# A change to a kernel

A Trainium2 kernel in raw Bass. Each change is traced through the code before it is run; then its result is given, and at the end why.

## The inputs

From the reference program:

~~~python
kernel_name = 'mk_sandwich_d2_jaxref_r8_ec12b3'
~~~

The reference program's inputs, by name, type and shape:

~~~text
L0_attn_x: float32 [4, 512, 256]
L0_attn_rms_w: float32 [256]
L0_attn_wq: float32 [256, 256]
L0_attn_bq: float32 [256]
L0_attn_wk: float32 [256, 256]
L0_attn_bk: float32 [256]
L0_attn_wv: float32 [256, 256]
L0_attn_bv: float32 [256]
L0_attn_wo: float32 [256, 256]
L0_attn_bo: float32 [256]
L0_ffn_Wg: float32 [256, 8]
L0_ffn_w1: float32 [8, 256, 1024]
L0_ffn_w2: float32 [8, 1024, 256]
L1_attn_W_qkv: float32 [768, 256]
L1_attn_W_proj: float32 [256, 256]
L1_ffn_gate_w: float32 [8, 256]
L1_ffn_w_gate: float32 [8, 128, 256]
L1_ffn_w_up: float32 [8, 128, 256]
L1_ffn_w_down: float32 [8, 256, 128]
L1_ffn_sh_gate: float32 [256, 256]
L1_ffn_sh_up: float32 [256, 256]
L1_ffn_sh_down: float32 [256, 256]
L1_ffn_se_gate_w: float32 [1, 256]
~~~

## The kernel

This version passes the check below. Parts that the changes do not touch are left out, as marked.

~~~python
from contextlib import ExitStack
import numpy as np
import concourse.bass as bass
from concourse import mybir
F32 = mybir.dt.float32
BF16 = mybir.dt.bfloat16
F32R = mybir.dt.float32r
I32 = mybir.dt.int32
U32 = mybir.dt.uint32
ALU = mybir.AluOpType
ACT = mybir.ActivationFunctionType
AX_X = mybir.AxisListType.X
P = 128
BATCH, SEQ, D = 4, 512, 256
HEADS, HD = 16, 16
KC = D // P
TPB = SEQ // P
TILES = BATCH * TPB
# ... lines 19 to 26 left out
CLEAR = TPB
E0, FF, CAP = 8, 1024, 640
FC = FF // P
CT = CAP // P
SLOTS = E0 * CAP
# ... lines 32 to 36 left out
def keep_busy(nc, ps, ident, cols, count):
    for _ in range(count):
        nc.tensor.matmul(ps[:, 0:SEQ], ident[:, :], cols, start=True, stop=True)
# ... lines 40 to 42 left out
class Joining:
    def __init__(self, nc, ctx, keep, tag, then_stats=True, shift=None):
        self.nc, self.keep, self.then_stats, self.shift = nc, keep, then_stats, shift
        sb = lambda n, shape: ctx.enter_context(nc.sbuf_tensor(f"{tag}_{n}", shape, F32))
        sem = lambda n: ctx.enter_context(nc.semaphore(f"{tag}_{n}"))
# ... lines 48 to 51 left out
        self.gate, self.minus_half = keep["gate"], keep["minus_half"]
# ... lines 53 to 73 left out
        sub = self.keep["sub"]
# ... lines 75 to 93 left out
        x, sub = self.keep["x"], self.keep["sub"]
# ... lines 95 to 128 left out
STACKS = 3
EARLY = {"qk": [P, KC, 4, P], "rms_w": [P, KC], "bias": [P, 4], "rot1": [P, SEQ], "rot2": [P, SEQ]}
SECOND = {"v": [P, KC, D], "bias_v": [P, KC], "bias_o": [P, D], "o": [P, KC, D], "g": [P, KC, E0]}
DEEP = 2 * TPB
# ... lines 133 to 177 left out
        T = (b - 1) * GROUPS
# ... lines 179 to 192 left out
        T = (b + 1) * GROUPS
# ... lines 194 to 197 left out
    last = BATCH - 1
    first = [("yt", 0, 0), ("yt", 0, 1)] + [("pr", 0, j) for j in project_order(rope)]
    values = [("v", 0, 0), ("v", 0, 1)]
    first = first + values if rope else first[:4] + values + first[4:]
# ... lines 202 to 220 left out
        T, at = start[name]
# ... lines 222 to 225 left out
def attention_phase(nc, keep, w, layer, route, w1=None, w2=None, early=None, stacks=None, wide=None, first=None):
    wide = wide or []
    rope = layer == 0
    scale = 2 * float(HD) ** -0.5 if rope else float(D) ** -0.5
    DIMS = HD // 2 if rope else HD
    PER_TILE = LEAD // (3 * DIMS)
    Q_TILES = HPG // PER_TILE
    TILE_HEADS = P // DIMS
    PT = 2 * HEADS // TILE_HEADS
    x, sub, mean, rstd, rin = keep["x"], keep["sub"], keep["mean"], keep["rstd"], keep["rin"]
    ident, identb, mask_q, minus_half = keep["ident"], keep["identb"], keep["mask_q"], keep["minus_half"]
# ... lines 237 to 240 left out
    with ExitStack() as ctx:
        def sb(name, shape, dt=F32):
            return ctx.enter_context(nc.sbuf_tensor(f"a{layer}_{name}", shape, dt))
        def psum(name, shape, dt=F32):
            return ctx.enter_context(nc.psum_tensor(f"a{layer}_{name}", shape, dt))
        def sem(name):
            held_sems.append(nc.alloc_semaphore(name=f"a{layer}_{name}"))
            return held_sems[-1]
# ... lines 249 to 292 left out
        gates, get_at = route["gates"], route["get_at"]
        if rope:
# ... lines 295 to 304 left out
            before, ones = sb("before", [P, P], BF16), sb("ones", [P, P], BF16)
            picked, rank, fits = sb("picked", [P, 2, TILES, E0]), sb("rank", [P, 2, TILES]), sb("fits", [P, 2, TILES])
            slot, far, put_at = sb("slot", [P, 2, TILES]), sb("far", [P, 2, TILES]), first["put_at"]
            slot_both, slot_e0 = sb("slot_both", [P, 2, TPB]), sb("slot_e0", [P, TPB])
            spare = [k[:, :, :].rearrange("p k n -> p (k n)") for k in k_st]
            chip_rows = [[[spare[b][:, (k * TPB + i) * D:(k * TPB + i + 1) * D] for i in range(TPB)] for k in range(2)]
                         for b in range(2)]
# ... lines 312 to 318 stand in the diff
            n_chain, n_var_ready, n_root = [[sem(f"{n}{i}") for i in range(2)] for n in ("n_chain", "n_var_ready", "n_root")]
            N_TILES = (slice(TPB, 2 * TPB), slice(2 * TPB, TILES))
# ... lines 321 to 323 left out
            slots_ready, scattered = sem("slots_ready"), first["scattered"]
        else:
            rows2 = [sb(f"rows2_{i}", [P, 2, D]) for i in range(DEEP)]
            c_stats, c_moments = sb("c_stats", [P, TPB, 6]), sb("c_moments", [P, 2, TPB, 2])
            c_var, c_inv = sb("c_var", [P, 2, TPB]), sb("c_inv", [P, TPB])
            gathered = [sem(f"gathered{i}") for i in range(DEEP)]
            scaled_done, summed, c_joined = sem("scaled_done"), sem("summed"), sem("c_joined")
            c_stats_done, c_moments_done, c_var_ready, c_root = [
                [sem(f"{n}{i}") for i in range(2)] for n in ("c_stats_done", "c_moments_done", "c_var_ready", "c_root")]
# ... lines 333 to 345 left out
        def tile(a, n):
            return a[:, n, :]
# ... lines 348 to 351 left out
        def _(sp):
# ... lines 353 to 360 left out
            def store_pieces(b, at):
                j = ORDER[at]
                sp.wait_ge(hi_done, b * PT + (at + 1))
                rows = slice(0, 2) if j < PT // 2 else slice(0, 3, 2)
# ... lines 365 to 370 left out
            def load_stacks(t):
# ... lines 372 to 376 left out
                for which in range(2):
                    if g % SHARED == 0:
                        sp.wait_ge(pieces_out[which], 16 * b * PT + 32 * (g // SHARED + 1))
                    for h in range(HPG):
                        tile_no, at = divmod(g * HPG + h, TILE_HEADS)
                        rows = slice(h % PER_TILE * 3 * DIMS, (h % PER_TILE + 1) * 3 * DIMS)
                        dst = (q_st[t % STACKS][rows, h // PER_TILE, :], k_st[t % STACKS][rows, h, :])[which]
                        src = scratch[b % 2, which * (PT // 2) + tile_no].rearrange("r (d h) s -> r d h s", h=TILE_HEADS)
                        sp.dma_start(dst.bitcast(F32), src[:, :, at, :].rearrange("r d s -> (r d) s"))\
                          .then_inc(first_keys[h] if t == 0 and which == 1 else stacked[t % STACKS], 16)
# ... lines 387 to 393 stand in the diff
            if wide:
                load_wide(0)
# ... lines 396 to 400 left out
            for t in range(1, STACKS):
                load_stacks(t)
            for T in range(STEPS):
# ... lines 404 to 411 stand in the diff
                    sp.dma_start(w2["raw"][:, :, :], w["w2"][0].rearrange("(c p) d -> p c d", p=P)).then_inc(second_in, 16)
                if g in (1, 2) and b + 1 < BATCH:
                    for at in range(PT):
                        if (at == PT - 1) == (g == 2):
                            store_pieces(b + 1, at)
# ... lines 417 to 422 stand in the diff
                  .then_inc(keep["first_rows"], 16)
        @block.gpsimd
        def _(pool):
            def normalise(b, i):
                n = b * TPB + i
                if i == 0 and rope:
                    pool.wait_ge(n_chain[min(b, 2) - 1], 3)
                    pool.wait_ge(n_root[min(b, 2) - 1], 1)
# ... lines 431 to 437 stand in the diff
                pool.wait_ge(exps, t * PROBS + (4, 8, 8, 10)[n])
                blocks = (probs[:, 0:4, 0:P], probs[:, 4:8, 0:P], probs[:, 4:8, 3 * P:SEQ],
                          probs[:, 8:10, :].rearrange("p k (h n) -> p (k h) n", h=2)[:, :, 0:P])[n]
                nc.gpsimd.affine_select(out=blocks, in_=blocks, compare_op=ALU.is_ge, fill=0.0, base=0,
                                        pattern=[[0, HPG], [1, P]], channel_multiplier=-1).then_inc(masked, 1)
            def turn(b, which):
                pool.wait_ge(rotated, b * 4 + 2 * which + 2)
                nc.gpsimd.tensor_tensor(part[which][:, 0, :], part[which][:, 0, :], part[which][:, 1, :],
                                        ALU.add).then_inc(turned, 1)
# ... lines 447 to 468 left out
            def route_tables():
                nc.gpsimd.iota(numbers[:, :], [[1, E0]], base=0, channel_multiplier=0,
                               allow_small_or_imprecise_dtypes=True).then_inc(route_consts, 1)
# ... lines 472 to 478 left out
            def residual(b, half):
                pool.wait_ge(scaled_rows, b * TPB + 2 * half + 2)
                rows = resid[b % 2][:, 2 * half:2 * half + 2, :]
# ... lines 482 to 488 left out
            def scatter(n, choices=(0, 1)):
# ... lines 490 to 492 left out
                for k in choices:
                    nc.gpsimd.indirect_dma_start(
                        out=w["dispatched"][:, :], out_offset=bass.IndirectOffsetOnAxis(ap=put_at[:, k, n:n + 1], axis=0),
                        in_=sub[:, n, :], in_offset=None, bounds_check=SLOTS - 1, oob_is_err=False).then_inc(scattered, 16)
            def slot_columns():
                emptied(pool, ("out", 2, 1))
                nc.gpsimd.iota(columns.rearrange("p (t n) -> p t n", t=CT), [[1, CT], [CT, P]], base=0, channel_multiplier=0,
                               allow_small_or_imprecise_dtypes=True).then_inc(columns_ready, 1)
            def rows_lower(b, i):
                pool.wait_ge(rows_hi, (b - 2) * TPB + i + 1)
# ... lines 503 to 512 stand in the diff
                        bounds_check=SLOTS - 1, oob_is_err=False).then_inc(gathered[n % DEEP], 16)
            def combine_root(which, b):
                pool.wait_ge(c_var_ready[which], b + 1)
                out = (c_inv[:, :], rstd[:, b * TPB:(b + 1) * TPB])[which]
                nc.gpsimd.tensor_tensor(out, c_var[:, which, :], minus_half[:, :].to_broadcast([P, TPB]),
                                        ALU.pow).then_inc(c_root[which], 1)
            if rope:
# ... lines 520 to 526 left out
                    normalise(1, i)
                first_root(0, 1)
                first_root(1, 1)
# ... lines 530 to 538 stand in the diff
                    gather(n)
                combine_root(0, 1)
                combine_root(1, 1)
# ... lines 542 to 604 left out
        def _(act):
# ... lines 606 to 655 left out
            def scaled(b, i):
# ... lines 657 to 663 left out
                nc.scalar.activation(resid[b % 2][:, i, :], tile(x, n), ACT.Identity,
                                     scale=rstd[:, n:n + 1]).then_inc(scaled_rows, 1)
# ... lines 666 to 671 left out
            def rows_upper(i):
                act.wait_ge(ry_ready, 2 * TPB + i + 1)
                nc.scalar.copy(chip_rows[0][0][i], tile(sub, 2 * TPB + i)).then_inc(rows_hi, 1)
            def rows_of_last(i):
                n = (BATCH - 1) * TPB + i
                act.wait_ge(bias_ready, 1)
                nc.scalar.activation(chip_rows[1][0][i], tile(x, n), ACT.Identity, bias=row_bias[:, i:i + 1],
                                     scale=rstd[:, n:n + 1]).then_inc(rows_hi, 1)
# ... lines 680 to 686 stand in the diff
                kind, b, n = name
                if kind == "yt":
                    y_evac(b, n)
                elif kind == "rt":
                    route_evac(b, n)
                elif kind == "pr" and not rope:
# ... lines 693 to 705 left out
            def clear_stack(i):
                nc.scalar.copy(k_st[i][0:LEAD, :, :],
                               keep["level"][0:LEAD, 0:1].unsqueeze(1).to_broadcast([LEAD, HPG, SEQ])).then_inc(cleared_rows, 1)
                put_ones(i)
# ... lines 710 to 712 left out
            def clear_values(count):
                for b in range(2):
                    for i in range(TPB):
                        nc.scalar.copy(v[:, b, i, :, HD:VW], level(0, v[:, b, i, :, HD:VW])).then_inc(v_zeroed, 1)
                act.wait_ge(v_zeroed, count)
                for b in range(2):
                    last = nc.scalar.copy(v[:, b, :, :, HD:HD + 1].rearrange("p i h c -> p i (h c)"),
                                          level(1, v[:, b, :, :, HD:HD + 1].rearrange("p i h c -> p i (h c)")))
                last.then_inc(v_ready, 1)
            if not rope:
# ... lines 723 to 730 stand in the diff
                y_evac(0, c)
            if rope:
                put_ones(1)
                clear_stack(2)
# ... lines 735 to 740 left out
            for i in range(2):
                v_evac(0, i)
# ... lines 743 to 748 stand in the diff
                b, g = divmod(T, GROUPS)
                for s in range(MAXES):
# ... lines 751 to 755 left out
                    if prob_at(T, s):
# ... lines 757 to 760 left out
                        nc.scalar.activation(probs[:, k, :], ps_b[k % B_BANKS][:, :], ACT.Exp,
                                             scale=scale).then_inc(exps, 1)
# ... lines 763 to 806 left out
        def _(pe):
# ... lines 808 to 944 left out
            def first_of_memory():
                pe.wait_ge(keep["first_rows"], 16)
                for c in range(KC):
                    for t in range(CT):
                        for a, z in ((t * P, min(t * P + P, HALF)), (max(t * P, HALF), t * P + P)):
                            if a < z:
# ... lines 951 to 957 stand in the diff
                    pe.wait_ge(hot_e0, 2 * n + half + 1)
                    for c in range(KC):
                        for k, ready in ((0, rows_hi), (1, rows_lo)):
# ... lines 961 to 967 stand in the diff
                pe.wait_ge(weights_in, 16 * 3)
            def fill_whole(name):
# ... lines 970 to 993 left out
            turn_identity(nc, ps_b[1], ident, 30 if rope else 14)
            def late_turns(T, s):
# ... lines 996 to 1002 stand in the diff
                    if T < STEPS:
                        if s == 0:
                            if not rope and T < STACKS:
# ... lines 1006 to 1008 left out
                            pe.wait_ge(stacked[T % STACKS], 16 * HPG * (2 * (T // STACKS + 1) - (T % STACKS == 0)))
# ... lines 1010 to 1032 left out
            for name in FINAL:
                if rope and name in FINAL_TURNS:
                    if name == ("ot", BATCH - 1, 0):
                        pe.wait_ge(exps, STEPS * PROBS)
# ... lines 1037 to 1047 stand in the diff
        def _(dve):
            def first_rows():
                for i in range(TPB):
                    nc.vector.tensor_scalar(tile(sub, i), tile(x, i), mean[:, i:i + 1], (rin if rope else rstd)[:, i:i + 1],
                                            ALU.subtract, ALU.mult).then_inc(y_first, 1)
            def small_constants():
                nc.vector.tensor_copy(identr[:, :], ident[:, :]).then_inc(identr_ready, 1)
# ... lines 1055 to 1169 left out
            def after(ins):
                links[0] += 1
                ins.then_inc(chain, 1)
                dve.wait_ge(chain, links[0])
# ... lines 1174 to 1241 left out
            def last_bias():
                at = slice((BATCH - 1) * TPB, TILES)
                dve.wait_ge(x_root, BATCH)
                nc.vector.scalar_tensor_tensor(row_bias[:, :], mean[:, at], -1.0, rstd[:, at], ALU.mult,
                                               ALU.mult).then_inc(bias_ready, 1)
            def weigh(b):
                at = slice(b * TPB, (b + 1) * TPB)
                dve.wait_ge(exp_done, (b + 1) * TPB)
                after(nc.vector.tensor_reduce(total[:, at], expd[:, at, 0:E0], AX_X, ALU.add))
                after(nc.vector.reciprocal(inv_total[:, at], total[:, at]))
                nc.vector.tensor_tensor(gates[:, 0, at], expd[:, at, E0], inv_total[:, at], ALU.mult)
                after(nc.vector.tensor_tensor(gates[:, 1, at], expd[:, at, E0 + 1], inv_total[:, at], ALU.mult))
# ... lines 1254 to 1259 stand in the diff
                        dve.wait_ge(keep["x_loaded"][n // TPB], 16)
                    last = nc.vector.bn_stats(n_stats[:, n, :], tile(x, n))
                return last
            def first_variance(r):
# ... lines 1264 to 1269 left out
                nc.vector.tensor_scalar(n_rms[:, at], n_moments[:, at, 1], 1.0 + EPS, EPS * EPS, ALU.mult,
                                        ALU.add).then_inc(n_var_ready[r], 1)
                nc.vector.tensor_scalar(n_var[:, at], n_moments[:, at, 1], EPS, None, ALU.add).then_inc(n_var_ready[r], 1)
                nc.vector.tensor_copy(mean[:, at], n_moments[:, at, 0]).then_inc(n_chain[r], 1)
# ... lines 1274 to 1280 stand in the diff
                nc.vector.scalar_tensor_tensor(tile(sub, n), rows2[n % DEEP][:, 1, :], gates[:, 1, n:n + 1],
                                               rows2[n % DEEP][:, 0, :], ALU.mult, ALU.add).then_inc(summed, 1)
                dve.wait_ge(summed, n + 1)
                nc.vector.bn_stats(c_stats[:, i, :], tile(sub, n)).then_inc(c_stats_done[0], 1)
            def combine_variance(which, b):
                dve.wait_ge(c_stats_done[which], (b + 1) * TPB)
                for i in range(TPB):
                    last = nc.vector.bn_aggr(c_moments[:, which, i, :], c_stats[:, i, :])
                last.then_inc(c_moments_done[which], 1)
                dve.wait_ge(c_moments_done[which], b + 1)
                if which == 1:
                    nc.vector.tensor_copy(mean[:, b * TPB:(b + 1) * TPB], c_moments[:, 1, :, 0])
                nc.vector.tensor_scalar(c_var[:, which, :], c_moments[:, which, :, 1], EPS, None,
                                        ALU.add).then_inc(c_var_ready[which], 1)
# ... lines 1295 to 1305 left out
            def evac(name):
                kind, b, n = name
# ... lines 1308 to 1323 left out
            if rope:
# ... lines 1325 to 1335 left out
                turn_first()
                lower_first()
# ... lines 1338 to 1347 stand in the diff
                    combine_stats(0, i)
                combine_variance(1, 0)
# ... lines 1350 to 1366 left out
            for T in range(STEPS + 2):
                b, g = divmod(T, GROUPS)
                for s in range(MAXES):
# ... lines 1370 to 1404 left out
                        choose_at((T - 13) // 2 + (T == 14))
                    if rope and (T, s) in ((13, 8), (16, 2), (17, 10)):
# ... lines 1407 to 1412 stand in the diff
                        if (T, s) == (2, 0):
                            combine_sum(2, 3)
                        if (T, s) == (2, 1):
                            combine_variance(0, 2)
# ... lines 1417 to 1463 left out
def setup_phase(nc, keep, x_in, early, stacks, w):
    x, ident, identb = keep["x"], keep["ident"], keep["identb"]
    with ExitStack() as ctx:
        filled, built = ctx.enter_context(nc.semaphore("filled")), ctx.enter_context(nc.semaphore("built"))
# ... lines 1468 to 1509 left out
def norm_phase(nc, keep, stacks, x_in, early, w):
    x, mean, rstd, rin = keep["x"], keep["mean"], keep["rstd"], keep["rin"]
    lo, hi = 0, TPB
    with ExitStack() as ctx:
        def sb(n, shape, dt=F32):
            return ctx.enter_context(nc.sbuf_tensor(f"norm_{n}", shape, dt))
        def sem(n):
            return ctx.enter_context(nc.semaphore(f"norm_{n}"))
# ... lines 1518 to 1553 left out
        def _(dve):
            done = [0]
            def after(ins):
                done[0] += 1
                ins.then_inc(chain, 1)
                dve.wait_ge(chain, done[0])
# ... lines 1560 to 1572 left out
def keep_all(nc, ctx):
    def sb(name, shape, dt=F32):
        return ctx.enter_context(nc.sbuf_tensor(f"kept_{name}", shape, dt))
    return {"x": sb("x", [P, XT, D]), "sub": sb("sub", [P, XT, D]), "mean": sb("mean", [P, XT]),
# ... lines 1577 to 1579 left out
            "gate": ctx.enter_context(nc.semaphore("gate"))}
# ... lines 1581 to 1585 left out
    cos, sin = np.cos(ang), np.sin(ang)
    return (np.where(even, cos, sin).astype(np.float32), np.where(even, -sin, cos).astype(np.float32))
def head_columns(a, dims, heads):
# ... lines 1589 to 1595 stand in the diff
    U_FILLS, T_FILLS, O_FILLS = 2 * FC, -(-KC * CT // 4), CT
    U_BANKS, T_BANKS, O_BANKS = 4, 2, 2
    W2_AT = 5
    with ExitStack() as ctx:
        def sb(n, shape, dt=F32):
            return ctx.enter_context(nc.sbuf_tensor(f"exp_{n}", shape, dt))
        def sem(n):
            return ctx.enter_context(nc.semaphore(f"exp_{n}"))
        def banks(n, count):
            return [ctx.enter_context(nc.psum_tensor(f"exp_ps_{n}{i}", [P, SEQ], F32)) for i in range(count)]
        rows = [w1["rows"], sb("rows1", [P, CT, D])]
        x_t = [sb(f"x_t_{n}", [P, KC * CAP], F32R) for n in ("hi", "lo")]
        h = [sb(f"h_{n}", [P, FC, CAP], F32R) for n in ("hi", "lo")]
# ... lines 1609 to 1614 stand in the diff
        u_full, u_hi, u_free = sem("u_full"), sem("u_hi"), sem("u_free")
        t_full, t_hi, t_free = sem("t_full"), sem("t_hi"), sem("t_free")
        o_full, o_free = sem("o_full"), sem("o_free")
        w1_hi_ready, w2_hi_ready = sem("w1_hi_ready"), sem("w2_hi_ready")
        w1_ready, w2_ready = sem("w1_ready"), sem("w2_ready")
        gate = keep["gate"]
        dispatched, results = w["dispatched"], w["results"]
# ... lines 1622 to 1632 left out
        def store(sp, it, p):
            held(sp, gate, o_free, fills(it, p, O_FILLS, O_FILLS + O_BANKS))
            sp.dma_start(results[bass.ds((it * PAIR + p) * CAP, CAP), :].rearrange(
                "(p t) d -> p (t d)", t=CT), out[p][:, :]).then_inc(stored[p], 16)
        block = ctx.enter_context(nc.Block())
        @block.sync
        def _(sp):
            for p in range(PAIR):
                sp.sem_inc(stored[p], 16)
            sp.sem_inc(w2_in, 16)
# ... lines 1643 to 1648 stand in the diff
            with sp.Fori(0, E0 // PAIR - 1) as it:
                for p in range(PAIR):
                    e = it * PAIR + p
                    held(sp, gate, w2_ready, e + 1)
                    load_weights(sp, "w2", w2, w2_in, e + 1)
                    held(sp, gate, t_full, fills(it, p, T_FILLS, 2 * T_FILLS))
                    load_rows(sp, e + 3, 1 - p)
                    held(sp, gate, w1_ready, e + 2)
                    load_weights(sp, "w1", w1, w1_in, e + 2)
                    store(sp, it, p)
            sp.wait_ge(w2_ready, E0 - 1)
            load_weights(sp, "w2", w2, w2_in, E0 - 1)
# ... lines 1661 to 1666 stand in the diff
                sp.dma_start(results[(E0 - 1) * CAP:E0 * CAP, :].rearrange("(p t) d -> p (t d)", t=CT)[:, cols],
                             out[PAIR - 1][:, cols]).then_inc(stored[PAIR - 1], 16)
            sp.wait_ge(stored[0], 16 * (E0 // PAIR + 1))
            sp.wait_ge(stored[PAIR - 1], 16 * (E0 // PAIR + O_FILLS))
# ... lines 1671 to 1676 stand in the diff
                    nc.gpsimd.indirect_dma_start(
                        out=dispatched[:, :], out_offset=bass.IndirectOffsetOnAxis(ap=first["put_at"][:, k, n:n + 1], axis=0),
                        in_=keep["sub"][:, n, :], in_offset=None, bounds_check=SLOTS - 1,
                        oob_is_err=False).then_inc(first["scattered"], 16)
            def lower(of, hi_ready, count, ready):
                held(pool, gate, hi_ready, count)
                nc.gpsimd.tensor_tensor(of["lo"][:, :, :], of["raw"][:, :, :], of["hi"][:, :, :].bitcast(F32),
                                        ALU.subtract).then_inc(ready, 1)
            with pool.Fori(0, E0 // PAIR) as it:
# ... lines 1686 to 1691 stand in the diff
                src, dst = t_block(n)
                act.wait_ge(t_full, fills(it, p, T_FILLS, n + 1))
                nc.scalar.copy(x_t[0][:, dst], ps_t[(p * T_FILLS + n) % T_BANKS][:, src]).then_inc(t_hi, 1)
            def upper(of, loaded, count, ready):
                act.wait_ge(loaded, count)
                nc.scalar.copy(of["hi"][:, :, :], of["raw"][:, :, :]).then_inc(ready, 1)
            for r in FIRST:
                nc.scalar.copy(x_t[0][:, r * HALF:(r + 1) * HALF], ps_u[r][:, 0:HALF]).then_inc(first_hi, 1)
            act.sem_inc(t_hi, T_FILLS)
            with act.Fori(0, E0 // PAIR) as it:
                for p in range(PAIR):
                    for n in range(U_FILLS):
                        f, half = divmod(n, 2)
                        act.wait_ge(u_full, fills(it, p, U_FILLS, n + 1))
                        nc.scalar.activation(h[0][:, f, half * HALF:(half + 1) * HALF],
                                             ps_u[n % U_BANKS][:, 0:HALF], ACT.Relu).then_inc(u_hi, 1)
                        if n == W2_AT:
                            upper(w2, w2_in, it * 32 + 16 * (p + 1), w2_hi_ready)
                    t_upper(it, p + 1, 0)
# ... lines 1711 to 1716 stand in the diff
            dve.sem_inc(t_free, T_BANKS)
            dve.sem_inc(o_free, O_BANKS)
            def t_lower(it, p, n):
                src, dst = t_block(n)
                dve.wait_ge(t_hi, fills(it, p, T_FILLS, n + 1))
                nc.vector.tensor_tensor(x_t[1][:, dst], ps_t[(p * T_FILLS + n) % T_BANKS][:, src],
                                        x_t[0][:, dst].bitcast(F32), ALU.subtract).then_inc(t_free, 1)
# ... lines 1724 to 1736 left out
            dve.sem_inc(t_free, T_FILLS)
            with dve.Fori(0, E0 // PAIR) as it:
                for p in range(PAIR):
                    for n in range(U_FILLS):
                        f, half = divmod(n, 2)
                        cols = slice(half * HALF, (half + 1) * HALF)
                        dve.wait_ge(u_hi, fills(it, p, U_FILLS, n + 1))
# ... lines 1744 to 1753 stand in the diff
                pe.wait_ge(t_free, fills(it, p, T_FILLS, fill + 1))
                bank = ps_t[(p * T_FILLS + fill) % T_BANKS]
                for n in range(4 * fill, min(4 * fill + 4, KC * CT)):
                    c, t = divmod(n, CT)
# ... lines 1758 to 1772 left out
            def outputs(it, p, t):
                pe.wait_ge(o_free, fills(it, p, O_FILLS, t + 1))
                bank = ps_o[(p * O_FILLS + t) % O_BANKS]
                if t == 1:
                    pe.wait_ge(u_free, fills(it, p, U_FILLS, U_FILLS + U_BANKS))
                rows_at = slice(t * P, (t + 1) * P)
                for f in range(FC):
                    if t == 0:
                        pe.wait_ge(u_free, fills(it, p, U_FILLS, U_BANKS + 2 * f + 1))
                    nc.tensor.matmul(bank[:, :], h[0][:, f, rows_at], w2["both"][:, f, :, :].rearrange("p k d -> p (k d)"),
                                     start=(f == 0), stop=False, skip_group_check=True)
                    last = nc.tensor.matmul(bank[:, 0:D], h[1][:, f, rows_at], w2["hi"][:, f, :], start=False,
# ... lines 1785 to 1791 stand in the diff
                    pe.wait_ge(w1_ready, it * PAIR + (p + 1))
                    hidden(it, p)
                    pe.wait_ge(w2_ready, it * PAIR + (p + 1))
                    for t in range(CT):
                        outputs(it, p, t)
                        if t == 0:
# ... lines 1798 to 1803 stand in the diff
    NR = NE + NE % 2
    LO_AT = 16
# ... lines 1806 to 1808 left out
    with ExitStack() as ctx:
        def sb(n, shape, dt=F32):
            return ctx.enter_context(nc.sbuf_tensor(f"dense_{n}", shape, dt))
        def psum(n, shape, dt=F32):
            return ctx.enter_context(nc.psum_tensor(f"dense_{n}", shape, dt))
        def sem(n):
            return ctx.enter_context(nc.semaphore(f"dense_{n}"))
# ... lines 1816 to 1832 left out
        ps_g, ps_u, ps_x, ps_t = [psum(f"ps_{n}", [P, SEQ]) for n in "guxt"]
# ... lines 1834 to 1837 left out
        y_ready, y_hi, t_full, t_free = sem("y_ready"), sem("y_hi"), sem("t_full"), sem("t_free")
# ... lines 1839 to 1841 left out
        down_done, out_done, stored, gate = sem("down_done"), sem("out_done"), sem("stored"), keep["gate"]
# ... lines 1843 to 2093 left out
            def after(ins, b, c):
                ins.then_inc(chain, 1)
                dve.wait_ge(chain, c if b == 0 else CHAIN_0 + (b - 1) * CHAIN_N + c)
# ... lines 2097 to 2226 left out
def program(nc, io, out):
    with ExitStack() as ctx:
        keep = keep_all(nc, ctx)
        scratch = [nc.dram_tensor(f"scratch{i}", (2, n, 3, P, SEQ), F32, kind="Internal").ap() for i, n in enumerate((2, 4))]
        dispatched = nc.dram_tensor("dispatched", ((E0 + 1) * CAP, D), F32, kind="Internal").ap()
        results = nc.dram_tensor("results", (SLOTS, D), F32, kind="Internal").ap()
        mix_rows = nc.dram_tensor("mix_rows", (BATCH, E1 + 1, SEQ), F32, kind="Internal").ap()
        keep["cleared"] = ctx.enter_context(nc.semaphore("cleared"))
        keep["x_loaded"] = [ctx.enter_context(nc.semaphore(f"x_loaded{b}")) for b in range(BATCH)]
        keep["early_in"] = {n: ctx.enter_context(nc.semaphore(f"early_{n}")) for n in EARLY | SECOND}
        keep["first_rows"] = ctx.enter_context(nc.semaphore("first_rows"))
        keep["table_in"] = ctx.enter_context(nc.semaphore("table_in"))
        route = {"gates": ctx.enter_context(nc.sbuf_tensor("gates", [P, 2, TILES], F32)),
                 "get_at": ctx.enter_context(nc.sbuf_tensor("get_at", [P, 2, TILES], U32))}
# ... lines 2241 to 2247 stand in the diff
            w2 = {"raw": moe.enter_context(nc.sbuf_tensor("w2_raw", [P, FC, D], F32))}
            experts = {n[3:]: a for n, a in io.items() if n.startswith("m0_")} | {"dispatched": dispatched,
                                                                                 "results": results}
            first = {n[3:]: a for n, a in io.items() if n.startswith("a0_")} | experts | {"scratch": scratch[0]}
            with ExitStack() as soon:
                early = {n: soon.enter_context(nc.sbuf_tensor(f"early_{n}", shape, F32))
                         for n, shape in (EARLY | SECOND).items()}
                stacks = stack_buffers(lambda n, shape, dt=F32: soon.enter_context(nc.sbuf_tensor(f"a0_{n}", shape, dt)), True)
                setup_phase(nc, keep, io["x"], early, stacks, first)
                norm_phase(nc, keep, stacks, io["x"], early, first)
# ... lines 2258 to 2264 stand in the diff
                        | {"scratch": scratch[1], "results": results}, 1, route, wide=wide)
        dense_phase(nc, keep, {n[3:]: a for n, a in io.items() if n.startswith("m1_")} | {"mix_rows": mix_rows}, wide, out)
def laid_out(inputs):
    a = {n: np.asarray(v) for n, v in inputs.items()}
    even, odd, every = list(range(0, HD, 2)), list(range(1, HD, 2)), list(range(HEADS))
# ... lines 2270 to 2290 left out
def kernel(**inputs):
# ... lines 2292 to 2295 left out
    io = {n[3:]: nc.dram_tensor(n, v.shape, mybir.dt.from_np(v.dtype), kind="ExternalInput").ap()
# ... lines 2297 to 2300 left out
~~~

## The check

Each version is built for the chip and then run in the instruction-level simulator with its race detector on. The run must end, and the outputs must be finite and agree with the reference within bounds. A version can fail by a data race, a semaphore race, a deadlock, NaN or inf, wrong values, a read of memory that it has not written, or a refusal by the build. The simulator fills memory that was never written with NaN and refuses most reads of bytes that still belong to an earlier tile. The race detector takes semaphore waits and drains, with what follows from them, as order. Queue order serves between TensorE's matmuls and transposes, except in the row-tile case below; on another engine it does not order a compute instruction's write after an earlier compute instruction's read, whatever the distance. It also counts as data races, when nothing orders them, two engines on one PSUM bank and 32-partition quadrant, reads included; two matmuls from different row tiles of one tiling mode into one bank and quadrant; and two Pool instructions in which different Q7 cores both read or both write the same 16 partitions, the cores being counted from each operand's start partition. A wait on an engine's compute instruction covers its earlier compute instructions. Most reads of SBUF or PSUM bytes last written under another tensor's name are refused, padding included.

## Change 1, to the kernel above

~~~diff
--- before.py
+++ after.py
@@ -312,7 +312,7 @@
             HALF = CAP // 2
             halves = [spare[2][:, m * HALF:(m + 1) * HALF] for m in range(6)]
             halves += [a[:, 0:HALF] for a in hi + lo] + [a[:, 0, 0:HALF] for a in q_st[0:2]]
-            row_bias = sb("row_bias", [P, TPB])
+            row_bias, last_gate = sb("row_bias", [P, TPB]), sb("last_gate", [P, 2, TPB])
             columns = resid[0][:, :, :].rearrange("p i d -> p (i d)")[:, 0:CAP]
             columns_ready, hot_e0, rows_hi, rows_lo = sem("columns_ready"), sem("hot_e0"), sem("rows_hi"), sem("rows_lo")
             bias_ready, tile_added = sem("bias_ready"), sem("tile_added")
@@ -387,7 +387,8 @@
             def clear_slots(first, last):
                 for m in range(first, last):
                     e, at = divmod(m, 2)
-                    slots = w["dispatched"][e * CAP:(e + 1) * CAP, :].rearrange("(p t) d -> p t d", t=CT)
+                    rows = w["dispatched"][e * CAP:(e + 1) * CAP, :] if e <= E0 else w["results"][(E0 - 1) * CAP:E0 * CAP, :]
+                    slots = rows.rearrange("(p t) d -> p t d", t=CT)
                     a, n = at * CLEAR, min(CLEAR, CT - at * CLEAR)
                     sp.dma_start(slots[:, a:a + n, :], sub[:, TILES - CLEAR:TILES - CLEAR + n, :])\
                       .then_inc(keep["cleared"], 16)
@@ -404,8 +405,8 @@
                 b, g = divmod(T, GROUPS)
                 if STACKS <= T + 1 < STEPS:
                     load_stacks(T + 1)
-                if rope and T < 6:
-                    clear_slots(3 * T, 3 * T + 3)
+                if rope and T < 7:
+                    clear_slots(3 * T, min(3 * T + 3, 2 * (E0 + 2)))
                 if rope and T == 9:
                     sp.dma_start(w1["raw"][:, :, :], w["w1"][0].rearrange("(c p) f -> p c f", p=P)).then_inc(first_in, 16)
                 if rope and T == 12:
@@ -417,6 +418,8 @@
                 if wide and g == 3 and b + 1 < BATCH:
                     load_wide(b + 1)
             if rope:
+                sp.wait_ge(first["slots_in"], 1)
+                sp.dma_start(first["list"], first["slots"][:, :]).then_inc(first["slots_out"], 16)
                 sp.wait_ge(second_in, 16)
                 sp.wait_ge(scattered, 16 * 2 * 2 * TPB)
                 sp.dma_start(w1["rows"][:, :, :], w["dispatched"][0:CAP, :].rearrange("(p t) d -> p t d", t=CT))\
@@ -431,7 +434,7 @@
                 elif i == 0:
                     pool.wait_ge(c_root[1], b + 1)
                 if b == BATCH - 1 and i == 0 and rope:
-                    pool.wait_ge(keep["cleared"], 16 * (E0 + 1) * -(-CT // CLEAR))
+                    pool.wait_ge(keep["cleared"], 16 * (E0 + 2) * -(-CT // CLEAR))
                 nc.gpsimd.tensor_scalar(tile(sub, n), tile(x, n), mean[:, n:n + 1],
                                         (rin if rope else rstd)[:, n:n + 1], ALU.subtract, ALU.mult).then_inc(y_ready, 1)
             def causal(t, n):
@@ -503,10 +506,10 @@
                 pool.wait_ge(ry_ready, b * TPB + i + 1)
                 nc.gpsimd.tensor_tensor(chip_rows[b - 2][1][i], tile(sub, b * TPB + i), chip_rows[b - 2][0][i].bitcast(F32),
                                         ALU.subtract).then_inc(rows_lo, 1)
-            def gather(n):
+            def gather(n, choices=(0, 1)):
                 if n >= DEEP:
                     pool.wait_ge(summed, n - DEEP + 1)
-                for k in range(2):
+                for k in choices:
                     nc.gpsimd.indirect_dma_start(
                         out=rows2[n % DEEP][:, k, :], out_offset=None, in_=w["results"][:, :],
                         in_offset=bass.IndirectOffsetOnAxis(ap=get_at[:, k, n:n + 1], axis=0),
@@ -530,9 +533,9 @@
                 route_tables()
                 pool.wait_ge(keep["early_in"]["bias_o"], 16)
             else:
-                for n in range(TPB + 1):
-                    gather(n)
+                gather(TPB, (0,))
                 combine_root(0, 0)
+                gather(TPB, (1,))
                 gather(TPB + 1)
                 combine_root(1, 0)
                 for n in range(TPB + 2, 2 * TPB):
@@ -680,7 +683,7 @@
                 nc.scalar.activation(tile(sub, n), tile(x, n), ACT.Identity, bias=row_bias[:, i:i + 1],
                                      scale=rstd[:, n:n + 1]).then_inc(ry_ready, 1)
             def combine_scale(n):
-                act.wait_ge(gathered[n % DEEP], 32 * (n // DEEP + 1))
+                act.wait_ge(gathered[n % DEEP], 32 * ((n - TPB) // DEEP + 1))
                 nc.scalar.activation(rows2[n % DEEP][:, 0, :], rows2[n % DEEP][:, 0, :], ACT.Identity,
                                      scale=gates[:, 0, n:n + 1]).then_inc(scaled_done, 1)
             def evac(name):
@@ -723,8 +726,6 @@
                 clear_stack(0)
                 nc.scalar.copy(nm[:, :, 0:LEAD], level(0, nm[:, :, 0:LEAD])).then_inc(v_zeroed, 1)
                 clear_values(2 * TPB + 1)
-                for i in range(1, STACKS):
-                    clear_stack(i)
             if rope:
                 act.wait_ge(keep["early_in"]["rms_w"], 16)
             for c in range(KC):
@@ -743,6 +744,8 @@
             if not rope:
                 for j in ORDER[2:4]:
                     upper_evac(0, j)
+                for i in range(1, STACKS):
+                    clear_stack(i)
             else:
                 act.wait_ge(keep["early_in"]["bias_v"], 16)
             for T in range(STEPS + 2):
@@ -951,7 +954,7 @@
                                 half = a // HALF
                                 nc.tensor.matmul(first["banks"][2 * c + half][:, a - half * HALF:z - half * HALF],
                                                  w1["rows"][:, t, c * P:(c + 1) * P], ident[:, a - t * P:z - t * P],
-                                                 start=(a == half * HALF), stop=False, skip_group_check=True)
+                                                 start=False, stop=False, skip_group_check=True)
             def first_of_chip(b, i):
                 for half in range(2):
                     n = (b - 2) * TPB + i
@@ -961,7 +964,7 @@
                             pe.wait_ge(ready, n + 1)
                             last = nc.tensor.matmul(first["banks"][2 * c + half][:, 0:HALF],
                                                     chip_rows[b - 2][k][i][:, c * P:(c + 1) * P],
-                                                    halves[(2 * n + half) % len(halves)], start=False,
+                                                    halves[(2 * n + half) % len(halves)], start=(n == 0 and k == 0),
                                                     stop=(n == 2 * TPB - 1 and k == 1), skip_group_check=True)
                 last.then_inc(tile_added, 1)
             if not rope:
@@ -996,7 +999,7 @@
                 if rope and T == STEPS and LAG <= s:
                     pe.wait_ge(a_free, STEPS * MAXES)
                     turn_identity(nc, ps_a[0], ident, 2)
-            FINAL_TURNS = {("ot", BATCH - 1, 0): 1, ("rk", 2, 0): 1, ("rt", BATCH - 1, 0): 3, ("lg", BATCH - 1, 0): 1}
+            FINAL_TURNS = {("ot", BATCH - 1, 0): 1, ("rk", 2, 0): 1, ("rt", BATCH - 1, 0): 1}
             TURNS = {(12, 9): 2, (12, 10): 2, (13, 0): 2, (13, 8): 2, (13, 9): 2, (15, 9): 3, (15, 10): 3}
             for T in range(STEPS + 2):
                 for s in range(MAXES):
@@ -1037,11 +1040,14 @@
                     keep_busy(nc, ps_b[1], ident, mask_f[:, :], FINAL_TURNS[name])
                 if rope and name == ("rk", BATCH - 1, 0):
                     first_of_memory()
-                    first_of_chip(2, 0)
                 fill_whole(name)
+                if rope and name == ("out", BATCH - 1, 1):
+                    for i in range(2):
+                        first_of_chip(2, i)
+                if rope and name == ("rt", BATCH - 1, 1):
+                    first_of_chip(2, 2)
             if rope:
-                for i in range(1, TPB):
-                    first_of_chip(2, i)
+                first_of_chip(2, TPB - 1)
                 for i in range(TPB):
                     first_of_chip(3, i)
         @block.vector
@@ -1254,6 +1260,14 @@
                 after(nc.vector.tensor_tensor(gates[:, :, at], gates[:, :, at], fits[:, :, at], ALU.mult))
                 after(nc.vector.tensor_tensor(slot[:, :, at], slot[:, :, at], fits[:, :, at], ALU.mult))
                 after(nc.vector.tensor_copy(get_at[:, :, at], slot[:, :, at]))
+            def last_expert_of_first():
+                at = slice(0, TPB)
+                nc.vector.tensor_tensor(first["slots"][:, :], slot[:, 0, at], slot[:, 1, at], ALU.max).then_inc(first["slots_in"], 1)
+                for k in range(2):
+                    last = nc.vector.scalar_tensor_tensor(last_gate[:, k, :], slot[:, k, at], float((E0 - 1) * CAP),
+                                                          gates[:, k, at], ALU.is_ge, ALU.mult)
+                after(last)
+                after(nc.vector.tensor_tensor(first["gate"][:, :], last_gate[:, 0, :], last_gate[:, 1, :], ALU.add))
             def first_stats(n0, n1):
                 for n in range(n0, n1):
                     if n % TPB == 0:
@@ -1274,7 +1288,7 @@
             def combine_sum(b, i):
                 n = b * TPB + i
                 if b < 2:
-                    dve.wait_ge(gathered[n % DEEP], 32 * (n // DEEP + 1))
+                    dve.wait_ge(gathered[n % DEEP], 32 * ((n - TPB) // DEEP + 1))
                     nc.vector.tensor_scalar(rows2[n % DEEP][:, 0, :], rows2[n % DEEP][:, 0, :], gates[:, 0, n:n + 1], None,
                                             ALU.mult).then_inc(scaled_done, 1)
                 dve.wait_ge(scaled_done, n + 1)
@@ -1338,10 +1352,12 @@
                 first_stats(3 * TPB, TILES).then_inc(n_chain[1], 1)
                 first_variance(1)
             else:
+                for i in range(TPB):
+                    nc.vector.bn_stats(c_stats[:, i, :], tile(sub, i)).then_inc(c_stats_done[0], 1)
+                combine_variance(0, 0)
+                dve.sem_inc(scaled_done, TPB)
+                dve.sem_inc(summed, TPB)
                 small_constants()
-                for i in range(TPB):
-                    combine_sum(0, i)
-                combine_variance(0, 0)
                 for i in range(TPB):
                     combine_join(0, i)
                 for i in range(TPB):
@@ -1407,6 +1423,8 @@
                         count((T - 13) // 2)
                     if rope and (T, s) in ((16, 3), (17, 5)):
                         weigh(T - 16)
+                    if rope and (T, s) == (16, 3):
+                        last_expert_of_first()
                     if not rope and T < 8:
                         if T == 1 and s in (5, 7, 9):
                             combine_sum(2, (s - 5) // 2)
@@ -1589,7 +1607,7 @@
     return a.reshape(a.shape[0], HEADS, HD)[:, heads][:, :, dims].transpose(0, 2, 1).reshape(a.shape[0], P)
 def chunked(a):
     return np.ascontiguousarray(np.moveaxis(a.reshape(a.shape[0] // P, P, *a.shape[1:]), 0, 1))
-def expert_phase(nc, keep, w, w1, w2, first):
+def expert_phase(nc, keep, w, w1, w2, first, route):
     ident = keep["ident"]
     PAIR = 2
     HALF = CAP // 2
@@ -1609,6 +1627,15 @@
         out = [sb(f"out{i}", [P, CT * D]) for i in range(PAIR)]
         ps_u, ps_t, ps_o = first["banks"], banks("t", T_BANKS), banks("o", O_BANKS)
         first_hi, first_lo = sem("first_hi"), sem("first_lo")
+        sub, gates, get_at = keep["sub"], route["gates"], route["get_at"]
+        slot_rows, slot_ids, slot_hot = sb("slot_rows", [P, SEQ]), sb("slot_ids", [P, CT]), sb("slot_hot", [P, CT, SEQ], F32R)
+        slot_rows_in, ids_ready, hots_done = sem("slot_rows_in"), sem("ids_ready"), sem("hots_done")
+        near_rows, near_scaled, near_sums, near_done = sem("near_rows"), sem("near_scaled"), sem("near_sums"), sem("near_done")
+        last_hi, last_lo, picked_full = sem("last_hi"), sem("last_lo"), sem("picked_full")
+        def last_part(k, t):
+            return x_t[k][:, t * D:(t + 1) * D]
+        def picked(i):
+            return ps_u[i // 2][:, i % 2 * D:(i % 2 + 1) * D]
         FIRST = (0, 2, 1, 3)
         rows_in, stored = [[sem(f"{n}{i}") for i in range(PAIR)] for n in ("rows_in", "stored")]
         w1_in, w2_in = sem("w1_in"), sem("w2_in")
@@ -1643,6 +1670,9 @@
             sp.wait_ge(keep["first_rows"], 16)
             sp.sem_inc(rows_in[0], 16)
             load_weights(sp, "w1", w1, w1_in, 1)
+            sp.wait_ge(first["slots_out"], 16)
+            sp.dma_start(slot_rows[:, :], first["list"].rearrange("p n -> (p n)").unsqueeze(0).to_broadcast([P, SEQ]))\
+              .then_inc(slot_rows_in, 16)
             sp.wait_ge(first["scattered"], 16 * 2 * TILES)
             load_rows(sp, 1, 1)
             load_rows(sp, 2, 0)
@@ -1661,6 +1691,7 @@
             sp.wait_ge(w1_ready, E0)
             sp.sem_inc(w1_in, 16)
             store(sp, E0 // PAIR - 1, 0)
+            sp.wait_ge(near_rows, 16 * 2 * TPB)
             for n in range(O_FILLS):
                 cols = slice(n * D, (n + 1) * D)
                 sp.wait_ge(o_free, E0 * O_FILLS - O_FILLS + n + 1 + O_BANKS)
@@ -1671,6 +1702,8 @@
         @block.gpsimd
         def _(pool):
             pool.sem_inc(w1_ready, 1)
+            nc.gpsimd.iota(slot_ids[:, :], [[1, CT]], base=(E0 - 1) * CAP, channel_multiplier=CT,
+                           allow_small_or_imprecise_dtypes=True).then_inc(ids_ready, 1)
             pool.wait_ge(u_full, 2)
             for n in range(LATE, TILES):
                 for k in range(2):
@@ -1686,6 +1719,19 @@
                 for p in range(PAIR):
                     lower(w2, w2_hi_ready, it * PAIR + (p + 1), w2_ready)
                     lower(w1, w1_hi_ready, it * PAIR + (p + 1), w1_ready)
+            pool.wait_ge(stored[0], 16 * (E0 // PAIR + 1))
+            pool.wait_ge(stored[1], 16 * (E0 // PAIR))
+            pool.wait_ge(first["scattered"], 16 * 2 * TILES)
+            for n in range(TPB):
+                for k in range(2):
+                    nc.gpsimd.indirect_dma_start(
+                        out=sub[:, k * TPB + n, :], out_offset=None, in_=results[:, :],
+                        in_offset=bass.IndirectOffsetOnAxis(ap=get_at[:, k, n:n + 1], axis=0),
+                        bounds_check=SLOTS - 1, oob_is_err=False).then_inc(near_rows, 16)
+            for t in range(CT - 1):
+                pool.wait_ge(last_hi, t + 1)
+                nc.gpsimd.tensor_tensor(last_part(1, t), out[PAIR - 1][:, t * D:(t + 1) * D], last_part(0, t).bitcast(F32),
+                                        ALU.subtract).then_inc(last_lo, 1)
         @block.scalar
         def _(act):
             def t_upper(it, p, n):
@@ -1711,6 +1757,15 @@
                     upper(w1, w1_in, it * 32 + 16 * (p + 1), w1_hi_ready)
                     for n in range(1, T_FILLS):
                         t_upper(it, p + 1, n)
+            act.wait_ge(t_free, E0 * T_FILLS + T_FILLS + T_BANKS)
+            for t in range(CT):
+                act.wait_ge(o_free, (E0 - 1) * O_FILLS + t + 1 + O_BANKS)
+                nc.scalar.copy(last_part(0, t), out[PAIR - 1][:, t * D:(t + 1) * D]).then_inc(last_hi, 1)
+                if t == CT - 2:
+                    act.wait_ge(near_rows, 16 * 2 * TPB)
+                    for n in range(TPB):
+                        nc.scalar.activation(sub[:, n, :], sub[:, n, :], ACT.Identity, scale=gates[:, 0, n:n + 1])\
+                            .then_inc(near_scaled, 1)
         @block.vector
         def _(dve):
             dve.sem_inc(u_free, U_BANKS)
@@ -1744,10 +1799,29 @@
                         nc.vector.scalar_tensor_tensor(h[1][:, f, cols], ps_u[n % U_BANKS][:, 0:HALF], 0.0,
                                                        h[0][:, f, cols].bitcast(F32), ALU.max,
                                                        ALU.subtract).then_inc(u_free, 1)
+                        if p == 1 and n % 3 == 0 and n // 3 < CT:
+                            if n == 0:
+                                dve.wait_ge(slot_rows_in, 16)
+                                dve.wait_ge(ids_ready, 1)
+                            nc.vector.tensor_scalar(slot_hot[:, n // 3, :].rearrange("q (i p) -> q i p", i=TPB),
+                                                    slot_rows[:, :].rearrange("q (p i) -> q i p", i=TPB), slot_ids[:, n // 3:n // 3 + 1], None,
+                                                    ALU.is_equal).then_inc(hots_done, 1)
                     for n in range(O_FILLS):
                         if n < T_FILLS:
                             t_lower(it, p + 1, n)
                         out_copy(it, p, n)
+            dve.wait_ge(last_hi, CT)
+            nc.vector.tensor_tensor(last_part(1, CT - 1), out[PAIR - 1][:, (CT - 1) * D:CT * D],
+                                    last_part(0, CT - 1).bitcast(F32), ALU.subtract).then_inc(last_lo, 1)
+            for n in range(TPB):
+                dve.wait_ge(near_scaled, n + 1)
+                nc.vector.scalar_tensor_tensor(sub[:, n, :], sub[:, TPB + n, :], gates[:, 1, n:n + 1], sub[:, n, :], ALU.mult,
+                                               ALU.add).then_inc(near_sums, 1)
+            dve.wait_ge(near_sums, TPB)
+            for n in range(TPB):
+                dve.wait_ge(picked_full, n + 1)
+                nc.vector.scalar_tensor_tensor(sub[:, n, :], picked(n), first["gate"][:, n:n + 1], sub[:, n, :], ALU.mult,
+                                               ALU.add).then_inc(near_done, 1)
         @block.tensor
         def _(pe):
             def transposes(it, p, fill):
@@ -1785,7 +1859,7 @@
                                             stop=(f == FC - 1), skip_group_check=True)
                 last.then_inc(o_full, 1)
             pe.sem_inc(t_full, T_FILLS)
-            keep_busy(nc, ps_o[0], ident, keep["x"][:, 0:2, :].rearrange("p a d -> p (a d)"), 2)
+            keep_busy(nc, ps_o[0], ident, keep["x"][:, 0:2, :].rearrange("p a d -> p (a d)"), 1)
             with pe.Fori(0, E0 // PAIR) as it:
                 for p in range(PAIR):
                     pe.wait_ge(t_free, fills(it, p, T_FILLS, T_FILLS + T_BANKS))
@@ -1798,6 +1872,18 @@
                             pe.wait_ge(rows_in[1 - p], it * 16 + 16 * (1 + p))
                         if t < T_FILLS:
                             transposes(it, p + 1, t)
+            pe.wait_ge(u_free, E0 * U_FILLS + U_BANKS)
+            pe.wait_ge(hots_done, CT * (E0 // PAIR))
+            for t in range(CT):
+                pe.wait_ge(last_hi, t + 1)
+                pe.wait_ge(last_lo, t + 1)
+                for i in range(TPB):
+                    for k in range(2):
+                        last = nc.tensor.matmul(picked(i), slot_hot[:, t, i * P:(i + 1) * P], last_part(k, t),
+                                                start=(t == 0 and k == 0 and i % 2 == 0), stop=(t == CT - 1 and k == 1),
+                                                skip_group_check=True)
+                    if t == CT - 1:
+                        last.then_inc(picked_full, 1)
 def dense_phase(nc, keep, w, wide, out):
     x, sub, mean, rstd, ident = keep["x"], keep["sub"], keep["mean"], keep["rstd"], keep["ident"]
     NE = E1 + 1
@@ -2241,7 +2327,12 @@
         with ExitStack() as moe:
             first_expert = {"banks": [moe.enter_context(nc.psum_tensor(f"shared{i}", [P, SEQ], F32)) for i in range(4)],
                             "put_at": moe.enter_context(nc.sbuf_tensor("put_at", [P, 2, TILES], U32)),
-                            "scattered": moe.enter_context(nc.semaphore("scattered"))}
+                            "scattered": moe.enter_context(nc.semaphore("scattered")),
+                            "slots": moe.enter_context(nc.sbuf_tensor("last_slots", [P, TPB], F32)),
+                            "gate": moe.enter_context(nc.sbuf_tensor("last_gate", [P, TPB], F32)),
+                            "slots_in": moe.enter_context(nc.semaphore("last_slots_in")),
+                            "slots_out": moe.enter_context(nc.semaphore("last_slots_out")),
+                            "list": nc.dram_tensor("last_list", (P, TPB), F32, kind="Internal").ap()}
             w1 = {part: moe.enter_context(nc.sbuf_tensor(f"w1_{part}", [P, KC, FF], F32 if part == "raw" else F32R))
                   for part in ("raw", "hi", "lo")}
             w1["rows"] = moe.enter_context(nc.sbuf_tensor("exp_rows0", [P, CT, D], F32))
@@ -2258,7 +2349,7 @@
                 attention_phase(nc, keep, first, 0, route, w1, w2, early, stacks, first=first_expert)
             w2["both"] = moe.enter_context(nc.sbuf_tensor("w2_both", [P, FC, 2, D], F32R))
             w2 |= {"hi": w2["both"][:, :, 0, :], "lo": w2["both"][:, :, 1, :]}
-            expert_phase(nc, keep, experts, w1, w2, first_expert)
+            expert_phase(nc, keep, experts, w1, w2, first_expert, route)
         wide = [(io[f"m1_{n}"], *(ctx.enter_context(nc.sbuf_tensor(f"w_{n}_{part}", [P, KC, HB * H1], F32R))
                                   for part in ("hi", "lo"))) for n in ("gate", "up")]
         attention_phase(nc, keep, {n[3:]: a for n, a in io.items() if n.startswith("a1_")}
~~~

### Trace

**Step 1, inventory.**
- Attention 0: new SBUF `last_gate`. `clear_slots` gains e=9, which zeroes the last expert's rows of `results`; the `cleared` wait becomes 16*10*2.
- SP stores `slots` to DRAM `list` (`slots_in`, `slots_out`).
- Layer 1: gathers skip tiles 0..3 and take `choices`. `gathered` counts are shifted. `clear_stack(1..2)` moves later. DVE takes batch 0 statistics straight from `sub`.
- PE: start flags move from `first_of_memory` to `first_of_chip`, and the calls are reordered. Turn counts fall.
- DVE: `last_expert_of_first` runs at (16,3).
- Expert phase: `slot_rows`, `slot_ids`, `slot_hot`, eight gathers into `sub`, hi/lo parts in `x_t`, matmuls into `picked(i)` in `ps_u`, and semaphores `near_*`, `last_hi`, `last_lo`, `picked_full`, `hots_done`.
- `program`: new tensors, semaphores and the `route` argument.

**Step 2, clearing.** Are all clears counted? T=0..5 issue m=0..17 and T=6 issues `clear_slots(18, min(21, 20))`, which is m=18,19 with e=9. That is 20 DMAs, or 320 increments, equal to 16*10*2. Rows 4480..5119 of `results` become zero before Pool's last normalise overwrites the source tiles. The expert phase's gathers of the last expert's slots therefore read zeros, as the last expert's stores wait for `near_rows`.

**Step 3, slot list.** `weigh(0)` ends with `slot` multiplied by `fits`. Then `slots = max(slot0, slot1)`, and `is_ge 4480` times the gate selects the last expert. `after(last)` waits on the second of the two instructions, and that covers the first. SP waits `slots_in` 1, and the expert phase waits `slots_out` 16 before reading `list`. Each byte has a writer before its reader.

**Step 4, start flags.** Does `start=(n == 0 and k == 0)` erase the memory part? It would if `first_of_memory` ran before `first_of_chip(2, 0)`. `first_of_memory` runs at ("rk", 3, 0) and the first three chip calls at ("out", 3, 1) and ("rt", 3, 1). `FINAL` is left out. Ranks need logits, which need the routed rows, which need the output projection, so "out" and "rt" of batch 3 come before its "rk". The start then comes first in each of the four banks. Any reuse of those banks by attention, and the place of ("rk", 2, 0), stand in left-out lines.

**Step 5, layer 1.** n=4 gives 32*(0//8+1)=32; n=8 gives 32; n=11 gives 32; n=12 gives 32*(8//8+1)=64. Slots 4..7 are filled by n=4..7 and again by 12..15, and slots 0..3 by n=8..11, so the counts match. `gather(12)` waits `summed` 5, which is four from `sem_inc` plus n=4. `gather(TPB, (0,))` and `(1,)` together give 32. `c_stats_done` reaches 4 before `combine_variance(0, 0)` proceeds. The moved stacks keep their order; their waits are left out.

**Step 6, hot matrix.** The list is flat in p*4+i, and `"q (p i) -> q i p"` reads it so. Ids are 4480+5q+t, matching the "(p t)" layout of `out`. The DVE test adds n=0,3,6,9,12: five per trip over 4 trips makes 20 = `CT * 4`. The input is fp32 in SBUF with an fp32 `[P,1]` scalar, which is legal.

**Step 7, gathers.** `stored[0]` reaches 16+4*16=80 and the wait is 80. `stored[1]` reaches 16+3*16=64 and the wait is 64. The last expert's five pieces are issued only after `near_rows` 128, so they cannot fill that count or touch rows being gathered. No cycle appears: Pool needs the last `store(…, 0)`, which precedes SP's `near_rows` wait.

**Step 8, reuse of `x_t`.** ACT waits `t_free` 24+3+2=29. The increments are 2+3+8*3=29, so all `t_lower` reads are over. `o_free` 35+t+1+2 stands behind expert 7's output fill t, and PE's hidden matmuls that read `x_t` come before it. The overwrite is ordered.

**Step 9, `last_lo`.** Two engines increment it: Pool for t=0..3 and DVE for t=4. DVE waits only `last_hi` 5, and ACT's path to `last_hi` 5 goes through `near_rows`, not through Pool's subtractions. PE's wait at t=3 is `last_lo` 4. Can three Pool increments and DVE's one meet it? No line forbids that, and then `last_part(1, 3)` would be read while Pool may still be writing it. In likely timing Pool's four short subtractions finish before the gathers land and DVE increments, so this run's values would be right, but the order is not guaranteed.

**Step 10, `picked`.** `picked(i)` is `ps_u[i // 2][:, i % 2 * D:...]`: i=0 and i=1 share bank 0, and i=2 and i=3 share bank 1. The start at i=0, k=0, t=0 clears the bank's bits, and i=1 then overwrites its own columns, so the accumulation is sound. At t=4:
- PE runs i=0, k=0,1 and increments `picked_full` to 1.
- PE goes straight on to i=1, k=0,1, writing columns 256..511 of bank 0 on all four quadrants.
- DVE waits `picked_full` n+1 = 1 and reads `picked(0)`, columns 0..255 of the same bank.

Does anything hold PE's i=1 matmuls behind that DVE read, or the read behind them? PE has no wait inside the i loop. DVE's other waits are `near_sums` 4, which concerns its own work, and `last_hi`. Nothing orders them. The Trainium skill's PSUM page says a TensorE write against a VectorE read in one bank and quadrant collides even at disjoint columns, and that the guard must be by bank. The pair i=2/i=3 repeats this in bank 1.

**Step 11, the rest.** `near_scaled` n+1 precedes each DVE sum, and `near_sums` 4 precedes the in-place adds. `ps_u` is free at `u_free` 8*16+4=132, matching the increments. The expert phase's growth of about 12.3 KiB leaves a total far below the limit; attention 0's total cannot be formed.

**Step 12, weighing.** Two faults remain in the tail of the expert phase. The bank overlap of step 10 is unordered on every schedule and counts as a data race. The mixed `last_lo` increments of step 9 come slightly earlier, and could be reported as a semaphore race, or as a data race on `x_t[1]`. Values would probably be right in the simulated timing. The forecast is a data race, with a semaphore race as the close alternative.

Verdict before the run: it fails with a data race (chance of passing: 6 in 100).

### Result

The version failed with a semaphore race.

~~~text
SemaphoreRace: DVE (I-5373) increments semaphore 140:exp_last_lo from 4 to 5 and is not ordered after PE (I-5972)'s wait for it >= 1, which can be met by Pool (I-4938) (incremented it to 1) and also by this update: on hardware the wait may pass after either.
~~~

## Trying a fix

Step 9 found the mixed `last_lo` writers: PE (I-5972) waits for 1 at t=0, met by Pool (I-4938), while DVE (I-5373) adds the fifth unordered. DVE must follow Pool's four increments. Step 10's bank overlap also needs DVE to wait for both tiles of a bank.

~~~diff
--- before.py
+++ after.py
@@ -1812,4 +1812,5 @@
                         out_copy(it, p, n)
             dve.wait_ge(last_hi, CT)
+            dve.wait_ge(last_lo, CT - 1)
             nc.vector.tensor_tensor(last_part(1, CT - 1), out[PAIR - 1][:, (CT - 1) * D:CT * D],
                                     last_part(0, CT - 1).bitcast(F32), ALU.subtract).then_inc(last_lo, 1)
@@ -1820,5 +1821,5 @@
             dve.wait_ge(near_sums, TPB)
             for n in range(TPB):
-                dve.wait_ge(picked_full, n + 1)
+                dve.wait_ge(picked_full, 2 * (n // 2 + 1))
                 nc.vector.scalar_tensor_tensor(sub[:, n, :], picked(n), first["gate"][:, n:n + 1], sub[:, n, :], ALU.mult,
                                                ALU.add).then_inc(near_done, 1)
~~~

DVE's update of `last_lo` now follows all four Pool increments, so no PE wait for 1 to 4 can be met by it out of order. Pool's subtractions need only `last_hi` 1 to 4, so no cycle arises. `picked_full` 2, 2, 4, 4 keeps each DVE read behind every matmul in its bank, and four increments arrive. The remaining risk is a fault in the left-out layer 1 lines, or a count around the moved gathers and stacks. Chance of passing: 77 in 100.

The patched version passed the check.

The run confirms that the patched version passes, though not on a chip; neither hunk was tested alone. The patch cures the fault and gives up DVE's last subtraction running beside Pool's. A semaphore of DVE's own would also do. "Pool's subtractions need only `last_hi` 1 to 4" is false: they also stand behind Pool's waits on `stored` and `scattered` and its gathers. No cycle follows, as none of these needs DVE's subtraction.

## Why change 1 failed

The message names an increment that is not ordered after a wait that it can meet. Such an increment is safe if it is ordered after the wait, or after the increments that the wait counted; here it is ordered after neither. Before the change this tail and `last_lo` did not exist, so no protection was removed.

A chip could be harmed too: if Pool fell behind, DVE's 1 would stand in for a missing Pool increment, and PE would read `last_part(1, t)` unfinished.

The trace in hindsight. Step 9 found the cause, but step 12 ranked it second. It called the bank overlap "unordered on every schedule" and left the `last_lo` fault as the "close alternative", although the missing order there is equally independent of timing. The printed code also fixes which is met first. PE's t=4 pass waits `last_lo` 5, which needs DVE's increment, while `picked_full` is raised only after that pass begins. DVE's increment therefore precedes any read of `picked(0)`.

Step 9 tested only the wait at t=3; the message names the wait for 1. Its claim that Pool likely finishes before the gathers land had no support; the message shows only that Pool's four increments came before DVE's.

Step 11's 12.3 KiB is wrong: 2048 + 20 + 10240 = 12308 bytes, about 12.0 KiB.

Step 10's list of DVE's other waits omits `near_scaled`; ACT raises it without waiting for PE's `picked` matmuls, so it orders nothing there. Step 10's bank fault agrees with the PSUM page of the Trainium skill, but the failing run stopped before it, so no run showed it. The patched version lacks it: DVE reads a bank only after `picked_full` has counted both of its tiles.

To carry over. When a change splits one counted loop between two engines that raise the same semaphore, check that each lower wait can be met only by the producer it guards, or that the other engine's increment is ordered after that wait or after the producer's increments that it counts. When two faults stand, see whether the second can be reached only past the increment that exposes the first.
